# A change to a kernel

A Trainium2 kernel in raw Bass. Each change is traced through the code before it is run; then its result is given, and at the end why.

## The inputs

From the reference program:

~~~python
kernel_name = 'mk_adaln_ffn_d4_seqx_r4_04f6e2'
~~~

The reference program's inputs, by name, type and shape:

~~~text
x: float32 [2, 1024, 256]
itok_B_0_8: int32 [2]
itok_B_0_2: int32 [2]
itok_B_0_30: int32 [2]
itok_B_0_15: int32 [2]
L0_cond_W1: float32 [10, 256, 64]
L0_cond_b1: float32 [10, 64]
L0_cond_W2: float32 [10, 64, 256]
L0_cond_b2: float32 [10, 256]
L0_cond_gamma: float32 [10, 256]
L0_cond_beta: float32 [10, 256]
L0_ffn_Wr: float32 [256, 8]
L0_ffn_br: float32 [8]
L0_ffn_W1: float32 [8, 256, 1024]
L0_ffn_b1: float32 [8, 1024]
L0_ffn_W2: float32 [8, 1024, 256]
L0_ffn_b2: float32 [8, 256]
L1_cond_W1: float32 [256, 64]
L1_cond_b1: float32 [64]
L1_cond_v: float32 [64]
L1_ffn_W1: float32 [8, 256, 1024]
L1_ffn_b1: float32 [8, 1024]
L1_ffn_W2: float32 [8, 1024, 256]
L1_ffn_b2: float32 [8, 256]
L1_ffn_Wr: float32 [256, 8]
L1_ffn_br: float32 [8]
L2_cond_W: float32 [32, 256, 256]
L2_cond_b: float32 [32, 256]
L2_ffn_w_red: float32 [256, 16]
L2_ffn_wg: float32 [8, 16]
L2_ffn_W1: float32 [8, 256, 512]
L2_ffn_b1: float32 [8, 512]
L2_ffn_W2: float32 [8, 512, 256]
L2_ffn_b2: float32 [8, 256]
L3_cond_weight: float32 [16, 256, 256]
L3_cond_bias: float32 [16, 256]
L3_ffn_router_weight: float32 [32, 256]
L3_ffn_e_score_bias: float32 [32]
L3_ffn_gate_up_proj: float32 [32, 256, 256]
L3_ffn_down_proj: float32 [32, 256, 128]
L3_ffn_shared_gate_w: float32 [256, 256]
L3_ffn_shared_up_w: float32 [256, 256]
L3_ffn_shared_down_w: float32 [256, 256]
~~~

## The kernel

This version passes the check below. Parts that the changes do not touch are left out, as marked.

~~~python
import concourse.bass as bass
from concourse import mybir
from contextlib import ExitStack
F32 = mybir.dt.float32
F32R = mybir.dt.float32r
I32 = mybir.dt.int32
ALU = mybir.AluOpType
ACT = mybir.ActivationFunctionType
AX = mybir.AxisListType
P = 128
B, SEQ, D = 2, 1024, 256
NT = B * SEQ // P
TPB = SEQ // P
CH = 512
NC = B * SEQ // CH
TPC = CH // P
# ... lines 17 to 26 left out
E3 = 32
E3S = 34
SPARSE = (1, 2)
BT = 256
BTT = BT // P
BLOCKS = B * SEQ // BT + 8
STEPS = BLOCKS // 2
SCOLS = BLOCKS * BTT
PW = D + 2
NCAR = 2 * TPB
def build(nc, t):
    with ExitStack() as ctx:
        def sb(name, shape, dt=F32):
            return ctx.enter_context(nc.sbuf_tensor(name, shape, dt))
        def sem(name):
            return ctx.enter_context(nc.semaphore(name))
        X = sb("x_tok", [P, NT, D])
# ... lines 44 to 55 left out
        W1l = sb("w1_lo", [P, 2, KD * SUB], F32R)
# ... lines 57 to 61 left out
        SC = sb("scratch", [P, 8, CH])
        G = sb("gates", [P, NT, E3S + 1])
        IO = sb("iota_f32", [P, 64])
        RS16 = sb("reset16", [P, 8 * NT])
        SLOTf = sb("slot_f32", [P, NT])
        SLOT = sb("slot", [P, NT], I32)
        SLO = sb("slot_low", [P, NT], I32)
        SHI = sb("slot_high", [P, NT], I32)
        LANE = sb("lane", [P, P], I32)
# ... lines 71 to 75 left out
        B2B = sb("b2_block", [P, 2, D])
        BLK = [sb(f"blocks{L}", [1, 64], I32) for L in SPARSE]
# ... lines 78 to 81 left out
        ZW = [[x[:, 0:NT * D // 2], x[:, NT * D // 2:]] for x in (Zf, SCf)]
        WB1h, WB1l = (x[:, 0:NT * D].rearrange("p (b n) -> p b n", b=2) for x in (TBh, TBl))
        WB2h, WB2l = (x[:].rearrange("p k n -> p (k n)").rearrange("p (b n) -> p b n", b=2) for x in (TAh, TAl))
        OHL = TBh[:, 0:NT * P].rearrange("p (t j) -> p t j", j=P)
# ... lines 86 to 102 left out
        RW = [GR if L == 2 else 8 if L < 2 else E3 for L in range(4)]
# ... lines 104 to 110 left out
        SM = sb("small", [P, 8, NT])
# ... lines 112 to 124 left out
        RS = SC[:, 7, :]
# ... lines 126 to 149 left out
        s_dve = sem("dve_step")
# ... lines 151 to 194 left out
        s_sub = sem("logits_shifted")
        s_exp = sem("logits_exp")
        s_gate = sem("gates")
# ... lines 198 to 222 left out
        s_used3 = sem("counts3_read")
        s_cnt3p = sem("counts3_ps")
        s_list3 = sem("list3")
        s_zd = sem("z_rows_stored")
# ... lines 227 to 233 stand in the diff
        s_add = sem("added")
        s_w1raw = [[sem(f"w1_raw{L}_{k}") for k in range(2)] for L in SPARSE]
        s_w1hi = [sem(f"w1_hi{L}") for L in SPARSE]
        s_w1sp = [sem(f"w1_split{L}") for L in SPARSE]
        s_w2raw = [[sem(f"w2_raw{L}_{k}") for k in range(2)] for L in SPARSE]
        s_w2hi = [sem(f"w2_hi{L}") for L in SPARSE]
        s_w2sp = [sem(f"w2_split{L}") for L in SPARSE]
        s_bb = [sem(f"b1_block{L}") for L in SPARSE]
        s_xb = [[sem(f"x_block{L}_{k}") for k in range(2)] for L in SPARSE]
# ... lines 243 to 246 left out
        s_yst = [[sem(f"y_stored{L}_{k}") for k in range(2)] for L in SPARSE]
# ... lines 248 to 257 left out
        def _(sp):
            sp.dma_start(IDS[0:1, 0:8], t["ids"]).then_inc(s_ids, 16)
            for c in range(NC):
                sp.dma_start(X[:, c * TPC:(c + 1) * TPC, :],
# ... lines 262 to 264 left out
            lang = [sp.value_load(IDS[0:1, b:b + 1], min_val=0, max_val=9) for b in range(B)]
            for b in range(B):
                sp.dma_start(W1r[:, b * KD * A0:(b + 1) * KD * A0].rearrange("p (k a) -> p k a", k=KD),
                             t["L0_cond_W1"][bass.ds(lang[b], 1), :, :].rearrange("o (k p) a -> p (o k) a", p=P)
                             ).then_inc(s_craw, 16)
                sp.dma_start(W1r[0:A0, 256 + b * D:256 + (b + 1) * D],
                             t["L0_cond_W2"][bass.ds(lang[b], 1), :, :].rearrange("o a d -> a (o d)")
                             ).then_inc(s_craw, 16)
            for b in range(B):
                sp.dma_start(CB0[:, b:b + 1], t["L0_cond_b1"][bass.ds(lang[b], 1), :].rearrange("o a -> a o")
                             ).then_inc(s_cb0, 16)
            for b in range(B):
                for n, name in enumerate(("L0_cond_b2", "L0_cond_gamma", "L0_cond_beta")):
                    sp.dma_start(HF[:, n, b * D:(b + 1) * D],
                                 t[name][bass.ds(lang[b], 1), :].broadcast_to([P, D])).then_inc(s_rows, 16)
            for L, name in enumerate(("L0_ffn_Wr", "L1_ffn_Wr", "L2_ffn_w_red", "L3_router_t")):
                sp.dma_start(Rr[L][:], t[name].rearrange("(k p) e -> p k e", p=P)).then_inc(s_small, 16)
            sp.dma_start(BR[0][:], t["L0_ffn_br"].unsqueeze(0).broadcast_to([P, 8])).then_inc(s_small, 16)
            sp.dma_start(BR[1][:], t["L1_ffn_br"].unsqueeze(0).broadcast_to([P, 8])).then_inc(s_small, 16)
            sp.dma_start(BR[3][:], t["L3_ffn_e_score_bias"].unsqueeze(0).broadcast_to([P, E3])).then_inc(s_small, 16)
# ... lines 285 to 287 left out
            sp.dma_start(CB1[:], t["L1_cond_b1"].unsqueeze(1)).then_inc(s_small, 16)
            sp.dma_start(V1[:], t["L1_cond_v"].unsqueeze(1)).then_inc(s_small, 16)
            sp.dma_start(WG[:, 0:GR], t["L2_ffn_wg"]).then_inc(s_small, 16)
            cat = [sp.value_load(IDS[0:1, 4 + b:5 + b], min_val=0, max_val=31) for b in range(B)]
            emb = [sp.value_load(IDS[0:1, 6 + b:7 + b], min_val=0, max_val=15) for b in range(B)]
            for b in range(B):
                sp.dma_start(CB3[:, b, :], t["L3_cond_b"][:, bass.ds(emb[b], 1), :].rearrange("p o k -> p (o k)")
                             ).then_inc(s_small, 16)
            def sub_weights(L, s):
                if L < 3:
                    sp.dma_start(W1r[:], t[f"L{L}_w1"][bass.ds(s, 1)].rearrange("o p f -> p (o f)")).then_inc(s_wraw[L], 16)
                    sp.dma_start(W2r[:], t[f"L{L}_w2"][bass.ds(s, 1)].rearrange("o p f -> p (o f)")).then_inc(s_wraw[L], 16)
                else:
                    sp.dma_start(W1r[:, 0:KD * D], t["L3_w1"][bass.ds(s, 1)].rearrange("o p f -> p (o f)")
                                 ).then_inc(s_wraw[L], 16)
                    sp.dma_start(W2r[:, 0:D], t["L3_w2"][bass.ds(s, 1)].rearrange("o p f -> p (o f)")
                                 ).then_inc(s_wraw[L], 16)
# ... lines 305 to 321 stand in the diff
                for c in range(NC):
                    sp.wait_ge(done, TPC * (c + 1))
                    sp.dma_start(ZD.rearrange("(t p) d -> p t d", p=P)[:, c * TPC:(c + 1) * TPC, :],
                                 Z[:, c * TPC:(c + 1) * TPC, :]).then_inc(s_zd, 16)
# ... lines 326 to 337 stand in the diff
                    sp.dma_start(W1r[:, b * KD * D:(b + 1) * KD * D].rearrange("p (k d) -> p k d", k=KD),
                                 t["L2_cond_W" if L == 0 else "L3_cond_weight"][bass.ds(row[b], 1), :, :]
                                 .rearrange("o (k p) d -> p (o k) d", p=P)).then_inc(s_craw, 16)
                for k in range(2):
                    sp.wait_ge(s_yst[L][k], steps * (16 * BTT))
# ... lines 343 to 346 left out
                if L == 0:
                    for b in range(B):
                        sp.dma_start(W2r[:, b * D:(b + 1) * D], t["L2_cond_b"][bass.ds(cat[b], 1), :]
                                     .broadcast_to([P, D])).then_inc(s_row, 16)
            for L in range(4):
                sp.wait_ge(s_csplit, L + 1)
                if L == 3:
                    sub_weights(3, E3)
                    sp.wait_ge(s_wsplit[3], 1)
                    sub_weights(3, E3 + 1)
                    sp.wait_ge(s_list3, 1)
                    steps = sp.value_load(L3G[0:1, 63:64], min_val=1, max_val=STEPS3)
                    with sp.Fori(2, E3S) as s:
                        with sp.If(s < steps * 2):
                            e = sp.value_load(L3W[0:1, bass.ds(s, 1)], min_val=0, max_val=E3S - 1)
# ... lines 362 to 375 left out
            for c in range(NC):
                sp.wait_ge(s_yfree[3], steps * (TPC * UPI) + max(0, YC - TPC * (NC - c - 1)))
                sp.dma_start(t["out"].rearrange("b (t p) d -> p (b t) d", p=P)[:, c * TPC:(c + 1) * TPC, :],
                             X[:, c * TPC:(c + 1) * TPC, :]).then_inc(s_out, 16)
            sp.wait_ge(s_out, 16 * NC)
        @block.gpsimd
        def _(gp):
            gp.dma_start(MODEi[:], t["L1_mode"].unsqueeze(0).broadcast_to([P, B])).then_inc(s_mode, 16)
# ... lines 384 to 387 left out
            gp.iota(LANE[:], [[1, P]], base=0, channel_multiplier=0).then_inc(s_const, 1)
# ... lines 389 to 414 left out
            gp.iota(SLOT[:], [[P, NT]], base=1, channel_multiplier=1).then_inc(s_const1, 1)
            gp.iota(TOKG[:], [[P, SCOLS]], base=B * SEQ + 1, channel_multiplier=1).then_inc(s_const1, 1)
            gp.wait_ge(s_rows, 16 * 3 * B)
            for n in range(NT):
                if n % TPC == 0:
                    gp.wait_ge(s_x[n // TPC], 16)
                gp.tensor_tensor(Z[:, n, :], X[:, n, :], HF[:, 0, n // TPB * D:(n // TPB + 1) * D], ALU.add).then_inc(s_xb2, 1)
# ... lines 422 to 427 left out
            def gather(L, i, k):
                q = i * 2 + k
                if i:
                    gp.wait_ge(s_xps[L], q - 1)
                for tt in range(BTT):
                    gp.indirect_dma_start(XB[:, k, tt, :], None, ZD,
                                          bass.IndirectOffsetOnAxis(ap=TOKG[:, q * BTT + tt:q * BTT + tt + 1], axis=0)
                                          ).then_inc(s_xb[L][k], 16)
# ... lines 436 to 445 stand in the diff
                    gp.wait_ge(s_yev[L], BTT * (q + 1) + tt + 1)
                    gp.indirect_dma_start(YD, bass.IndirectOffsetOnAxis(ap=TOKS[:, q * BTT + tt:q * BTT + tt + 1], axis=0),
                                          YB[:, k, tt, :], None).then_inc(s_yst[L][k], 16)
            for L in range(2):
                gp.wait_ge(s_tok, L + 1)
                gp.wait_ge(s_zd, 16 * NC * (L + 1))
                for k in range(2):
                    gather(L, 0, k)
                gp.wait_ge(s_list, L + 1)
                steps = gp.value_load(BLK[L][0:1, 63:64], min_val=1, max_val=STEPS)
# ... lines 456 to 477 stand in the diff
                nc.tensor.matmul(out, lh, rh, start=first, stop=False)
                nc.tensor.matmul(out, lh, rl, start=False, stop=False)
                return nc.tensor.matmul(out, ll, rh, start=False, stop=last)
            def transposes(n, src, ready, then=None):
                for c in range(NC):
# ... lines 483 to 491 left out
                    if then and c:
                        then(c - 1)
                if then:
                    then(NC - 1)
# ... lines 496 to 505 left out
            def logits(L):
                E = RW[L]
                for c in range(NC):
                    pe.wait_ge(s_lts, LT0[L] + c + 1)
                    for j in range(TPC):
                        n = c * TPC + j
                        last = nc.tensor.transpose(PS[:, 4, n * E:(n + 1) * E], LT[0:E, c, j * P:(j + 1) * P],
                                                   ident[0:E, 0:E])
                last.then_inc(s_lg, 1)
            def bias():
                pe.wait_ge(s_gate, 1)
                for n in range(NT):
                    last = nc.tensor.transpose(PS[0:8, 4 + n // TPC, (n % TPC) * P:(n % TPC + 1) * P],
                                               G[:, n, 0:8], ident[:])
                last.then_inc(s_gt, 1)
                pe.wait_ge(s_gts, 1)
                for n in range(NT):
                    if n >= 4:
                        pe.wait_ge(s_bu, n - 3)
                    nc.tensor.matmul(PS[:, 4 + n % 4, 0:D], SC[0:8, 4 + n // TPC, (n % TPC) * P:(n % TPC + 1) * P],
                                     B2[:], start=True, stop=True).then_inc(s_by, 1)
                pe.wait_ge(s_bu, NT)
            def ffn(L, gates):
                fh, fl = FEAT[L]
                def hidden(q, u):
                    s, c = (u // NC) % 2, u % NC
                    for f in range(FB):
                        if f == 0 and c == 0:
                            pe.wait_ge(s_wsplit[L], (q + NC) // NC if isinstance(q, int) else q[0] * 2 + u // NC + 1)
                        if not (isinstance(q, int) and q == 0):
                            pe.wait_ge(s_hhi[L], FB * (q[0] * UPI + u - 1) + f + 1)
                        for k in range(KD):
                            w = slice(k * SUB + f * P, k * SUB + (f + 1) * P)
# ... lines 539 to 542 left out
                def output(i, u):
                    s, c = u // NC, u % NC
                    pe.wait_ge(s_hlo[L], FB * (i * UPI + u + 1))
                    for j in range(TPC):
                        pe.wait_ge(s_yfree[L], TPC * (i * UPI + u) + j + 1)
                        for f in range(FB):
                            tok = slice(j * P, (j + 1) * P)
                            w = slice(f * D, (f + 1) * D)
# ... lines 551 to 564 left out
                    step(i, False)
                step(steps - 1, True)
            def ranks(L):
                pe.wait_ge(s_oh, L + 1)
                nc.tensor.matmul(PS[:, 5, 0:8 * NT], TM[:, 0, :], SC[:, 3, 0:8 * NT], start=True, stop=True)
# ... lines 570 to 577 stand in the diff
            def blocks(L):
                NF = LAYERS[SPARSE[L]][1] // P
                def trans(i, k):
                    first = isinstance(i, int) and i == 0
                    pe.wait_ge(s_xb[L][k], i * (16 * BTT) + 16 * BTT)
                    if not first:
                        pe.wait_ge(s_xlo[L], i * 2 + k - 1)
                    for m in range(KD):
                        for tt in range(BTT):
# ... lines 587 to 589 left out
                def hidden(i, k, first=False):
                    q = i * 2 + k
                    pe.wait_ge(s_xlo[L], q + 1)
                    pe.wait_ge(s_w1sp[L], q + 1)
                    for f in range(NF):
                        if not first or f >= 4:
                            pe.wait_ge(s_hhi[SPARSE[L]], NF * q + f - 3)
                        out = PS[:, f % 4, (f // 4) * BT:(f // 4 + 1) * BT]
                        for m in range(KD):
                            w = slice((m * NF + f) * P, (m * NF + f + 1) * P)
                            last = mm3(out, WB1h[:, k, w], WB1l[:, k, w], XTh[:, k, m, :], XTl[:, k, m, :],
                                       m == 0, m == KD - 1)
                        last.then_inc(s_hps[SPARSE[L]], 1)
                def output(i, k):
                    q = i * 2 + k
                    pe.wait_ge(s_w2sp[L], q + 1)
                    pe.wait_ge(s_hlo[SPARSE[L]], NF // 2 * (q + 1))
                    for j in range(BTT):
                        pe.wait_ge(s_yev[L], BTT * q + j + 1)
                        for f in range(NF):
                            tok = slice((f % 2) * BT + j * P, (f % 2) * BT + (j + 1) * P)
                            w = slice(f * D, (f + 1) * D)
# ... lines 612 to 631 left out
            def ffn3():
                fh, fl = FEAT[3]
                def hidden(i, u, first=False):
                    s, c = (u // NC) % 2, u % NC
                    if c == 0:
                        pe.wait_ge(s_wsplit[3], 1 if first else i * 2 + u // NC + 1)
# ... lines 638 to 681 left out
            transposes("x0", X, lambda c: pe.wait_ge(s_x[c], 16))
# ... lines 683 to 826 left out
        def _(act):
# ... lines 828 to 845 left out
            def ffn(L, gates):
                func = LAYERS[L][2]
                BL = B1[L]
                def unit(i, u, first=False):
                    s, c = (u // NC), u % NC
                    for f in range(FB):
                        if first:
# ... lines 853 to 859 left out
                        act.activation(HF[:, f, :], PS[:, f, :], func, bias=b1)
                        act.activation(HTh[:, u % 2, f, :], PS[:, f, :], func, bias=b1).then_inc(s_hhi[L], 1)
                def step(i, final):
                    n = (2 if final else 3) * FB
                    act.wait_ge(s_hhi[L], FB * (i * UPI + 1))
                    act.activation(BS[:, 0:n], BL[:, bass.ds(i * 2 * FB, n)], ACT.Copy).then_inc(s_b1[L], 1)
# ... lines 866 to 874 left out
            def blocks(L):
                func = LAYERS[SPARSE[L]][2]
                NF = LAYERS[SPARSE[L]][1] // P
                N1 = KD * NF * P
                act.wait_ge(s_list, L + 1)
                steps = act.value_load(BLK[L][0:1, 63:64], min_val=1, max_val=STEPS)
                def weights(i, k):
                    q = i * 2 + k
                    slot = BLK[L][0:1, q:q + 1] if isinstance(q, int) else BLK[L][0:1, bass.ds(q, 1)]
                    e = act.value_load(slot, min_val=0, max_val=7)
                    if not isinstance(q, int):
# ... lines 886 to 891 stand in the diff
                    act.activation(WB1h[:, k, 0:N1], ZW[k][0][:, 0:N1], ACT.Copy).then_inc(s_w1hi[L], 1)
                def xt(i, k):
                    q = i * 2 + k
                    act.wait_ge(s_xps[L], q + 1)
                    if not isinstance(q, int):
                        act.wait_ge(s_hps[SPARSE[L]], NF * (q - 1))
                    act.activation(XTh[:, k].rearrange("p k n -> p (k n)"), PS[:, 6 + k, :], ACT.Copy).then_inc(s_xhi[L], 1)
                def hidden(i, k, first=False):
                    q = i * 2 + k
                    act.wait_ge(s_bb[L], q + 1)
                    for f in range(NF):
                        act.wait_ge(s_hps[SPARSE[L]], NF * q + f + 1)
                        if not first:
                            act.wait_ge(s_hlo[SPARSE[L]], NF // 2 * (q - 1) + f // 2 + 1)
                            act.wait_ge(s_yev[L], BTT * q)
                        b1 = BB[:, k, f:f + 1]
                        part = slice((f % 2) * BT, (f % 2 + 1) * BT)
                        ps = PS[:, f % 4, (f // 4) * BT:(f // 4 + 1) * BT]
                        act.activation(HF[:, f // 2, part], ps, func, bias=b1)
                        act.activation(HTh[:, k, f // 2, part], ps, func,
                                       bias=b1).then_inc(s_hhi[SPARSE[L]], 1)
# ... lines 913 to 918 left out
                with act.Fori(0, STEPS) as i:
                    with act.If(i + 1 < steps):
                        weights(i + 1, 0)
                    with act.If(i < steps):
                        hidden(i, 1)
                    with act.If(i + 1 < steps):
# ... lines 925 to 945 left out
            for c in range(NC):
# ... lines 947 to 953 left out
                act.activation(HTh[0:A0, c % 2, 0, :], PS[0:A0, 4 + c % 2, :], ACT.Relu,
                               bias=CB0[:, b:b + 1]).then_inc(s_chi, 1)
                if c >= 2:
                    act.wait_ge(s_var, c - 1)
                    half = slice((c - 2) * TPB, (c - 1) * TPB)
                    act.activation(SM[:, 0, half], SM[:, 0, half], ACT.Sqrt).then_inc(s_std, 1)
# ... lines 960 to 963 left out
            for c in range(NC):
                act.wait_ge(s_ch, CH0[1] + c + 1)
                act.activation(HF[0:A0, c, :], PS[0:A0, 4 + c % 2, :], ACT.Tanh, bias=CB1[:, 0:1]).then_inc(s_chf, 1)
# ... lines 967 to 979 left out
            def pooled(b, h):
                act.wait_ge(s_den, 2 * b + h + 1)
                for j in range(TPC):
                    n = b * TPB + h * TPC + j
                    act.activation(Z[:, n, :], PS[:, h * TPC + j, 0:D], ACT.Copy, scale=SM[:, 2, n:n + 1]).then_inc(s_z1, 1)
# ... lines 985 to 1000 left out
            def linear_cond(L):
                transposes(f"x{L}", TBhv)
                CB = CB3
                for g in range(KD * NC):
# ... lines 1005 to 1009 left out
                    act.activation(TAh[:, m, c * CH:(c + 1) * CH], PS[:, 4 + g % 4, :], ACT.Identity,
                                   bias=CB[:, c // 2, m:m + 1]).then_inc(s_chi, 1)
# ... lines 1012 to 1016 left out
            act.activation(SM[0:8, 4, 0:1], SM[0:8, 4, 0:1], ACT.Sqrt).then_inc(s_sq, 1)
# ... lines 1018 to 1022 left out
            exps(3, NT * E3)
            ffn3()
        @block.vector
        def _(dve):
            steps_done = [0]
            def link(ins):
                steps_done[0] += 1
                ins.then_inc(s_dve, 1)
                dve.wait_ge(s_dve, steps_done[0])
            def lo(out, full, hi):
                return nc.vector.tensor_tensor(out, full, hi.bitcast(F32), ALU.subtract)
            def transposes(n, dh, dl, chunk=None):
                for g in range(KD * NC) if chunk is None else range(KD * chunk, KD * chunk + KD):
                    c, k = g // KD, g % KD
                    dve.wait_ge(s_thi, TR0[n] + g + 1)
                    lo(dl[:, k, c * CH:(c + 1) * CH], PS[:, g % 4, :], dh[:, k, c * CH:(c + 1) * CH]).then_inc(s_tlo, 1)
            def cond_split(L, parts):
                dve.wait_ge(s_craw, CRAW[L])
                for rows, cols in parts:
                    link(nc.vector.tensor_copy(W1h[0:rows, 1, cols], W1r[0:rows, cols]))
                    last = lo(W1l[0:rows, 1, cols], W1r[0:rows, cols], W1h[0:rows, 1, cols])
                    link(last)
                dve.sem_inc(s_csplit, 1)
            def split_into(L, buf, s, after):
                n1, n2 = (KD * SUB, FB * D) if L < 3 else (KD * D, D)
                dve.wait_ge(s_wraw[L], s * 32 + 32)
                if after is not None:
                    dve.wait_ge(s_yfree[L], TPC + after)
                nc.vector.tensor_copy(W1h[:, buf, 0:n1], W1r[:, 0:n1]).then_inc(s_whi[L], 1)
                nc.vector.tensor_copy(W2h[:, buf, 0:n2], W2r[:, 0:n2]).then_inc(s_whi[L], 1)
                dve.wait_ge(s_whi[L], s * 2 + 1)
# ... lines 1054 to 1060 stand in the diff
                dve.wait_ge(s_lg, L + 1)
                if L < 2:
                    link(nc.vector.tensor_tensor(lg, ps, BR[L][:].unsqueeze(1).broadcast_to([P, NT, E]), ALU.add))
                else:
                    link(nc.vector.tensor_copy(lg, ps))
                link(nc.vector.tensor_reduce(SM[:, 5, :], lg, axis=AX.X, op=ALU.max))
                nc.vector.tensor_tensor(lg, lg, SM[:, 5, :].unsqueeze(2).broadcast_to([P, NT, E]),
                                        ALU.subtract).then_inc(s_sub, 1)
# ... lines 1069 to 1096 stand in the diff
                tot, cum, off = (SC[:, 0, k * ET:(k + 1) * ET] for k in range(3))
                et = "p (e t) -> p e t"
                tmp = SC[:, 2, 0:ET].rearrange("p (t e) -> p t e", e=8)
                cmp = SC[:, 2, ET:ET + 64].rearrange("p (e k) -> p e k", k=8)
                own, upto, even = (SC[:, 2, 256 + 8 * k:264 + 8 * k] for k in range(3))
                dve.wait_ge(s_rank, L + 1)
                link(nc.vector.tensor_copy(tot.rearrange(et, e=8),
                                           PS[:, 5, ET:2 * ET].rearrange("p (t e) -> p e t", e=8)))
                link(nc.vector.tensor_tensor_scan(cum, RS16[:], tot, 0.0, ALU.mult, ALU.add))
                count = cum.rearrange(et, e=8)[:, :, NT - 1:NT]
                link(nc.vector.tensor_scalar(even, IO[:, 0:8], float(BT), None, ALU.mult))
                link(nc.vector.tensor_tensor(cmp, count.broadcast_to([P, 8, 8]),
                                             even.unsqueeze(1).broadcast_to([P, 8, 8]), ALU.is_gt))
                link(nc.vector.tensor_reduce(own, cmp, axis=AX.X, op=ALU.add))
                link(nc.vector.tensor_tensor_scan(upto, ONE[:, 0:8], own, 0.0, ALU.mult, ALU.add))
                link(nc.vector.tensor_tensor(own, upto, own, ALU.subtract))
                link(nc.vector.tensor_tensor(off, cum, tot, ALU.subtract))
                link(nc.vector.scalar_tensor_tensor(off.rearrange(et, e=8), own.unsqueeze(2).broadcast_to([P, 8, NT]),
                                                    float(BT), off.rearrange(et, e=8), ALU.mult, ALU.add))
                link(nc.vector.tensor_tensor(tmp, PS[:, 5, 0:ET].rearrange("p (t e) -> p t e", e=8),
# ... lines 1117 to 1131 stand in the diff
                                             IO[0:1, 0:BLOCKS].unsqueeze(2).broadcast_to([1, BLOCKS, 8]), ALU.is_le))
                link(nc.vector.tensor_reduce(exp, hit, axis=AX.X, op=ALU.add))
                link(nc.vector.tensor_scalar(exp, exp, 7.0, None, ALU.min))
                link(nc.vector.tensor_copy(BLK[L][:, 0:BLOCKS], exp))
                link(nc.vector.tensor_scalar(even[0:1], IO[0:1, 0:8], 2.0, None, ALU.mult))
# ... lines 1137 to 1144 stand in the diff
                link(nc.vector.tensor_single_scalar(EMPTY[:], inv, 0.0, ALU.is_equal))
                link(nc.vector.tensor_tensor(EMPTY[:], EMPTY[:], DUMP[:], ALU.mult))
                link(nc.vector.scalar_tensor_tensor(TOKS[:], inv, -1.0, EMPTY[:], ALU.add, ALU.add))
                dve.sem_inc(s_tok, 1)
            def blocks(L):
                NF = LAYERS[SPARSE[L]][1] // P
                N1, N2 = KD * NF * P, NF * D
                dve.wait_ge(s_list, L + 1)
                steps = dve.value_load(BLK[L][0:1, 63:64], min_val=1, max_val=STEPS)
                def w1_lo(q, k):
                    dve.wait_ge(s_w1hi[L], q + 1)
                    lo(WB1l[:, k, 0:N1], ZW[k][0][:, 0:N1], WB1h[:, k, 0:N1]).then_inc(s_w1sp[L], 1)
                def w2_split(i, k):
                    q = i * 2 + k
                    dve.wait_ge(s_w2raw[L][k], i * 16 + 16)
                    nc.vector.tensor_copy(WB2h[:, k, 0:N2], ZW[k][1][:, 0:N2]).then_inc(s_w2hi[L], 1)
                    dve.wait_ge(s_w2hi[L], q + 1)
                    lo(WB2l[:, k, 0:N2], ZW[k][1][:, 0:N2], WB2h[:, k, 0:N2]).then_inc(s_w2sp[L], 1)
                def x_lo(q, k):
                    dve.wait_ge(s_xhi[L], q + 1)
                    lo(XTl[:, k].rearrange("p k n -> p (k n)"), PS[:, 6 + k, :],
                       XTh[:, k].rearrange("p k n -> p (k n)")).then_inc(s_xlo[L], 1)
                def lows(q, k):
                    for f in range(NF // 2):
                        dve.wait_ge(s_hhi[SPARSE[L]], NF * q + 2 * f + 2)
# ... lines 1170 to 1185 stand in the diff
                        w1_lo(i * 2 + 2, 0)
                    with dve.If(i < steps):
                        w2_split(i, 1)
                        lows(i * 2 + 1, 1)
                    with dve.If(i + 1 < steps):
                        x_lo(i * 2 + 2, 0)
                    with dve.If(i < steps):
                        outputs(i, 0)
                    with dve.If(i + 1 < steps):
                        w1_lo(i * 2 + 3, 1)
# ... lines 1196 to 1198 left out
                    with dve.If(i < steps):
                        outputs(i, 1)
            def add_back(L, n0, dh, dl):
                for c in range(NC + 1):
                    if c < NC:
                        dve.wait_ge(s_x[c], 16 * (L + 2))
                        for n in range(c * TPC, (c + 1) * TPC):
                            nc.vector.scalar_tensor_tensor(X[:, n, :], Z[:, n, :], SM[:, 1, n:n + 1], X[:, n, :],
# ... lines 1207 to 1209 left out
            def bias():
                for n in range(NT):
                    dve.wait_ge(s_by, n + 1)
                    nc.vector.tensor_tensor(X[:, n, :], PS[:, 4 + n % 4, 0:D], X[:, n, :], ALU.add).then_inc(s_bu, 1)
            def ffn(L, gates):
                def lows(i, u, first=False):
                    for f in range(FB):
                        dve.wait_ge(s_hhi[L], f + 1 if first else FB * (i * UPI + u) + f + 1)
                        lo(HTl[:, u % 2, f, :], HF[:, f, :], HTh[:, u % 2, f, :]).then_inc(s_hlo[L], 1)
                def gated(i, u):
                    c = u % NC
                    e = i
                    for j in range(TPC):
                        n = c * TPC + j
                        dve.wait_ge(s_y[L], TPC * (i * UPI + u) + j + 1)
                        nc.vector.scalar_tensor_tensor(X[:, n, :], PS[:, 4 + j, 0:D], G[:, n, bass.ds(e, 1)],
                                                       X[:, n, :], ALU.mult, ALU.add).then_inc(s_yfree[L], 1)
# ... lines 1227 to 1235 left out
                dve.sem_inc(s_yfree[L], TPC)
# ... lines 1237 to 1242 left out
            def ffn3():
                def mid(i, u):
# ... lines 1245 to 1249 left out
                    lo(HTl[:, u % 2, 0, :], HF[:, 2 + u % 2, :], HTh[:, u % 2, 0, :]).then_inc(s_hlo[3], 1)
                def gated(i, u, e):
                    c = u % NC
                    for j in range(TPC):
                        n = c * TPC + j
                        dve.wait_ge(s_y[3], TPC * (i * UPI + u) + j + 1)
                        nc.vector.scalar_tensor_tensor(X[:, n, :], PS[:, 4 + j, 0:D], G[:, n, bass.ds(e, 1)],
                                                       X[:, n, :], ALU.mult, ALU.add).then_inc(s_yfree[3], 1)
                split_into(3, 0, 0, None)
                dve.sem_inc(s_yfree[3], YC)
                dve.sem_inc(s_hm3, 2)
                link(nc.vector.memset(G[:, :, E3:E3S], 1.0))
                link(nc.vector.memset(G[:, :, E3S:E3S + 1], 0.0))
                lg, pr = softmax(3, E3)
                link(nc.vector.tensor_tensor(pr, pr, bc(SM[:, 7, :], E3), ALU.mult))
                link(nc.vector.tensor_tensor(lg, pr, BR[3][:].unsqueeze(1).broadcast_to([P, NT, E3]), ALU.add))
                mid(0, 0)
                for n in range(NT):
                    last = nc.vector.max(SC[:, 4, n * 8:(n + 1) * 8], lg[:, n, :])
                link(last)
                mid(0, 1)
                gated(0, 0, E3)
                split_into(3, 1, 1, YC - TPC)
                bar = SC[:, 4, 0:NT * 8].rearrange("p (t e) -> p t e", e=8)[:, :, TOP_K - 1:TOP_K].broadcast_to([P, NT, E3])
                eq = SC[:, 2, :].rearrange("p (t e) -> p t e", e=E3)
                run = SC[:, 3, :].rearrange("p (t e) -> p t e", e=E3)
                gt = SC[:, 5, :].rearrange("p (t e) -> p t e", e=E3)
# ... lines 1277 to 1283 stand in the diff
                nc.vector.tensor_reduce(SC[:, 6, 0:E3], run.rearrange("p t e -> p e t"), axis=AX.X,
                                        op=ALU.add).then_inc(s_cnt3, 1)
                dve.wait_ge(s_cnt3, 1)
                mid(0, 2)
                gated(0, 1, E3)
                link(nc.vector.tensor_tensor(run, run, pr, ALU.mult))
                link(nc.vector.tensor_reduce(SM[:, 5, :], run, axis=AX.X, op=ALU.add))
                link(nc.vector.tensor_scalar(SM[:, 6, :], SM[:, 5, :], 1e-12, None, ALU.max))
                link(nc.vector.reciprocal(SM[:, 7, :], SM[:, 6, :]))
                link(nc.vector.tensor_tensor(G[:, :, 0:E3], run, bc(SM[:, 7, :], E3), ALU.mult))
                mid(0, 3)
                gated(0, 2, E3)
                mid(0, 4)
                gated(0, 3, E3)
                used, place, val = (SC[0:1, 7, 64 * k:64 * k + E3] for k in range(3))
                wl, gl, inuse = (SC[0:1, 7, 192 + 64 * k:192 + 64 * k + E3S] for k in range(3))
                num = SC[0:1, 7, 384:385]
                hit = Z[0:1, 0:5, :].rearrange("p a c -> p (a c)")[:, 0:E3S * E3].rearrange("p (i e) -> p i e", e=E3)
                dve.wait_ge(s_cnt3p, 1)
                link(nc.vector.tensor_single_scalar(used, PS[0:1, 5, 0:E3], 0.0, ALU.is_gt))
                dve.sem_inc(s_used3, 1)
                link(nc.vector.tensor_tensor_scan(place, ONE[0:1, 0:E3], used, 0.0, ALU.mult, ALU.add))
                link(nc.vector.tensor_scalar(num, place[:, E3 - 1:E3], 2.0, None, ALU.add))
                link(nc.vector.tensor_tensor(place, place, used, ALU.subtract))
                link(nc.vector.tensor_scalar(place, place, 2.0, None, ALU.add))
                link(nc.vector.tensor_tensor(val, used, IO[0:1, 0:E3], ALU.mult))
                link(nc.vector.tensor_tensor(hit, IO[0:1, 0:E3S].unsqueeze(2).broadcast_to([1, E3S, E3]),
                                             place.unsqueeze(1).broadcast_to([1, E3S, E3]), ALU.is_equal))
                link(nc.vector.tensor_tensor(hit, hit, val.unsqueeze(1).broadcast_to([1, E3S, E3]), ALU.mult))
                link(nc.vector.tensor_reduce(wl, hit, axis=AX.X, op=ALU.add))
                link(nc.vector.tensor_scalar(wl[:, 0:2], IO[0:1, 0:2], float(E3), None, ALU.add))
                mid(0, 5)
                gated(0, 4, E3 + 1)
# ... lines 1317 to 1355 left out
            def adapter_lo(c):
                dve.wait_ge(s_chi, CHI0[0] + c + 1)
                lo(HTl[0:A0, c % 2, 0, :], HF[0:A0, 3, :], HTh[0:A0, c % 2, 0, :]).then_inc(s_clo, 1)
            def variances(b):
                bs = slice(b * TPB, (b + 1) * TPB)
                dve.wait_ge(s_aggr, (b + 1) * TPB)
                nc.vector.tensor_scalar(SM[:, 0, bs], MV[:, bs, 1], LN_EPS, None, ALU.add).then_inc(s_var, 1)
# ... lines 1363 to 1391 left out
            for L in range(4):
                link(nc.vector.tensor_copy(Rh[L][:], Rr[L][:]))
                lo(Rl[L][:], Rr[L][:], Rh[L][:]).then_inc(s_rsplit, 1)
# ... lines 1395 to 1397 left out
            lg, pr = softmax(0, 8)
# ... lines 1399 to 1415 left out
            nc.vector.tensor_tensor(G[:, :, 0:8], term, pr, ALU.mult).then_inc(s_gate, 1)
# ... lines 1417 to 1419 left out
            dve.sem_inc(s_clo, 1)
# ... lines 1421 to 1424 left out
            dve.sem_inc(s_xr, 1)
# ... lines 1426 to 1501 left out
            def carry_out(b):
                row = SC[0:NCAR, 2 * b:2 * b + 2, :].rearrange("p a (t j) -> p (a t) j", j=P)
                dve.wait_ge(s_sc_sb, B)
                nc.vector.scalar_tensor_tensor(E2a.rearrange("p (t j) -> p t j", j=P), row, CM[:, b, 3:4],
                                               M2[:].unsqueeze(2).broadcast_to([NCAR, TPB, P]),
                                               ALU.subtract, ALU.max).then_inc(s_e2a, 1)
            def weights_lo(b, h):
                dve.wait_ge(s_phi, 2 * b + h + 1)
                lo(HTl[:, b, h, :], HF[:, h, :], HTh[:, b, h, :]).then_inc(s_plo, 1)
            def normalize(b, h):
                dve.wait_ge(s_pmm, 2 * b + h + 1)
                bs = slice(b * TPB + h * TPC, b * TPB + (h + 1) * TPC)
                link(nc.vector.tensor_tensor(SM[:, 4, bs], PS[:, h * TPC:(h + 1) * TPC, D], SM[:, 3, bs], ALU.mult))
                nc.vector.reciprocal(SM[:, 2, bs], SM[:, 4, bs]).then_inc(s_den, 1)
            scans(0)
            for b in range(B):
# ... lines 1518 to 1521 left out
                lo(E1l[:, b], E1a[:, b], E1h[:, b]).then_inc(s_e1l, 1)
# ... lines 1523 to 1526 left out
                lo(CARl[:, b, :], PS[0:NCAR, 7, 0:PW], CARh[:, b, :]).then_inc(s_carl, 1)
                dve.wait_ge(s_e2h, b + 1)
                lo(E2l[:, b], E2a, E2h[:, b]).then_inc(s_e2l, 1)
                weights_lo(b, 1)
                if b + 1 < B:
                    scans(b + 1)
                normalize(b, 0)
# ... lines 1534 to 1540 stand in the diff
                add_back(1, f"x{L}", TBhv, TBlv)
                for g in range(KD * NC):
                    c, m = g // KD, g % KD
                    dve.wait_ge(s_chi, CHI0[L] + g + 1)
                    lo(TAl[:, m, c * CH:(c + 1) * CH], HF[:, g % 4, :], TAh[:, m, c * CH:(c + 1) * CH]).then_inc(s_clo, 1)
            link(nc.vector.tensor_tensor(WG[:, GR:2 * GR], WG[:, 0:GR], WG[:, 0:GR], ALU.mult))
            nc.vector.tensor_reduce(SM[0:8, 4, 0:1], WG[:, GR:2 * GR], axis=AX.X, op=ALU.add).then_inc(s_ss, 1)
            cond_split(2, [(P, slice(0, B * KD * D))])
# ... lines 1549 to 1555 left out
            transposes("z2", TAh, TAl)
            dve.wait_ge(s_sq, 1)
            link(nc.vector.tensor_scalar(SM[0:8, 4, 1:2], SM[0:8, 4, 0:1], 1e-4, None, ALU.max))
            link(nc.vector.reciprocal(SM[0:8, 4, 2:3], SM[0:8, 4, 1:2]))
            nc.vector.tensor_scalar(WG[:, 2 * GR:3 * GR], WG[:, 0:GR], SM[0:8, 4, 2:3], None, ALU.mult).then_inc(s_wgn, 1)
# ... lines 1561 to 1567 stand in the diff
def kernel(**inputs):
    import numpy as np
    import concourse.bacc as bacc
    from concourse.bass_utils import run_bass_kernel_spmd
    a = {k: np.asarray(v) for k, v in inputs.items()}
# ... lines 1573 to 1580 left out
    for L, (E, F, _) in enumerate(LAYERS):
        w1, w2 = a[f"L{L}_ffn_W1"], a[f"L{L}_ffn_W2"]
        if L in SPARSE:
            ins[f"L{L}_w1"] = w1.reshape(E, KD, P, F).transpose(0, 2, 1, 3).reshape(E, P, KD * F)
            ins[f"L{L}_w2"] = w2.reshape(E, F // P, P, D).transpose(0, 2, 1, 3).reshape(E, P, F // P * D)
            ins[f"L{L}_b1_t"] = a[f"L{L}_ffn_b1"].reshape(E * F // P, P).T
            continue
        ins[f"L{L}_w1"] = w1.reshape(E, KD, P, F // SUB, SUB).transpose(0, 3, 2, 1, 4).reshape(-1, P, KD * SUB)
        ins[f"L{L}_w2"] = w2.reshape(E, F // SUB, FB, P, D).transpose(0, 1, 3, 2, 4).reshape(-1, P, FB * D)
        ins[f"L{L}_b1_t"] = a[f"L{L}_ffn_b1"].reshape(E * F // P, P).T
# ... lines 1591 to 1607 left out
~~~

## The check

Each version is built for the chip and then run in the instruction-level simulator with its race detector on. The run must end, and the outputs must be finite and agree with the reference within bounds. A version can fail by a data race, a semaphore race, a deadlock, NaN or inf, wrong values, a read of memory that it has not written, or a refusal by the build. The simulator fills memory that was never written with NaN and refuses most reads of bytes that still belong to an earlier tile. The race detector takes semaphore waits and drains, with what follows from them, as order. Queue order serves between TensorE's matmuls and transposes, except in the row-tile case below; on another engine it does not order a compute instruction's write after an earlier compute instruction's read, whatever the distance. It also counts as data races, when nothing orders them, two engines on one PSUM bank and 32-partition quadrant, reads included; two matmuls from different row tiles of one tiling mode into one bank and quadrant; and two Pool instructions in which different Q7 cores both read or both write the same 16 partitions, the cores being counted from each operand's start partition. A wait on an engine's compute instruction covers its earlier compute instructions. Most reads of SBUF or PSUM bytes last written under another tensor's name are refused, padding included.

## Change 1, to the kernel above

~~~diff
--- before.py
+++ after.py
@@ -227,7 +227,8 @@
         s_inv = sem("slots_onehot")
         s_invp = sem("slot_tokens_ps")
         s_tok = sem("slot_tokens")
-        s_b2 = [sem(f"b2_block{L}") for L in SPARSE]
+        s_b2 = [[sem(f"b2_block{L}_{k}") for k in range(2)] for L in SPARSE]
+        s_yb = [sem(f"y_buffer{L}") for L in SPARSE]
         s_oh = sem("onehot")
         s_rank = sem("ranks")
         s_list = sem("block_list")
@@ -305,17 +306,18 @@
             def block_weights(L):
                 F = LAYERS[SPARSE[L]][1]
                 w1, w2 = t[f"L{SPARSE[L]}_w1"], t[f"L{SPARSE[L]}_w2"]
-                def load(i, k):
+                def expert(i, k):
                     q = i * 2 + k
-                    first = isinstance(i, int)
-                    e = sp.value_load(BLK[L][0:1, q:q + 1] if first else BLK[L][0:1, bass.ds(q, 1)],
-                                      min_val=0, max_val=7)
-                    if not first:
-                        sp.wait_ge(s_w1sp[L], q - 1)
+                    return sp.value_load(BLK[L][0:1, q:q + 1] if isinstance(q, int) else BLK[L][0:1, bass.ds(q, 1)],
+                                         min_val=0, max_val=7)
+                def load_w1(i, k, e):
+                    if not isinstance(i, int):
+                        sp.wait_ge(s_w1sp[L], i * 2 + k - 1)
                     sp.dma_start(ZW[k][0][:, 0:KD * F], w1[bass.ds(e, 1)].rearrange("o p f -> p (o f)")
                                  ).then_inc(s_w1raw[L][k], 16)
-                    if not first:
-                        sp.wait_ge(s_w2sp[L], q - 1)
+                def load_w2(i, k, e):
+                    if not isinstance(i, int):
+                        sp.wait_ge(s_w2sp[L], i * 2 + k - 1)
                     sp.dma_start(ZW[k][1][:, 0:KD * F], w2[bass.ds(e, 1)].rearrange("o p f -> p (o f)")
                                  ).then_inc(s_w2raw[L][k], 16)
                 done = s_z1 if L == 0 else s_z2
@@ -326,12 +328,19 @@
                 sp.wait_ge(s_list, L + 1)
                 steps = sp.value_load(BLK[L][0:1, 63:64], min_val=1, max_val=STEPS)
                 sp.wait_ge(s_zd, 16 * NC * (L + 1))
-                load(0, 0)
-                load(0, 1)
+                first = [expert(0, k) for k in range(2)]
+                load_w1(0, 0, first[0])
+                for k in range(2):
+                    sp.wait_ge(s_xb[L][k], 16 * BTT)
+                load_w1(0, 1, first[1])
+                for k in range(2):
+                    load_w2(0, k, first[k])
                 with sp.Fori(0, STEPS) as i:
                     with sp.If(i + 1 < steps):
                         for k in range(2):
-                            load(i + 1, k)
+                            e = expert(i + 1, k)
+                            load_w1(i + 1, k, e)
+                            load_w2(i + 1, k, e)
                 sp.wait_ge(s_xps[L], steps * 2)
                 row = cat if L == 0 else emb
                 for b in range(B):
@@ -436,10 +445,11 @@
             def bias(L, i, k):
                 q = i * 2 + k
                 e = gp.value_load(BLK[L][0:1, q:q + 1], min_val=0, max_val=7)
-                if i:
-                    gp.wait_ge(s_yst[L][k], 16 * BTT * i)
                 gp.dma_start(B2B[:, k, :], t[f"L{SPARSE[L]}_ffn_b2"][bass.ds(e, 1), :].broadcast_to([P, D])
-                             ).then_inc(s_b2[L], 16)
+                             ).then_inc(s_b2[L][k], 16)
+            def buffer_left(L, i, k):
+                gp.wait_ge(s_yst[L][k], 16 * BTT * i)
+                gp.sem_inc(s_yb[L], 1)
             def scatter(L, i, k):
                 q = i * 2 + k
                 for tt in range(BTT):
@@ -456,22 +466,29 @@
                 with gp.If(steps > 1):
                     for k in range(2):
                         gather(L, 1, k)
-                bias(L, 0, 0)
+                for k in range(2):
+                    bias(L, 0, k)
+                gp.sem_inc(s_yb[L], 2)
                 for i in range(STEPS):
                     if i + 2 < STEPS:
                         with gp.If(steps > i + 2):
                             gather(L, i + 2, 0)
                     with gp.If(steps > i):
-                        bias(L, i, 1)
+                        if i:
+                            buffer_left(L, i, 1)
                         scatter(L, i, 0)
-                    if i + 2 < STEPS:
-                        with gp.If(steps > i + 2):
-                            gather(L, i + 2, 1)
                     if i + 1 < STEPS:
                         with gp.If(steps > i + 1):
                             bias(L, i + 1, 0)
+                            if i + 2 < STEPS:
+                                with gp.If(steps > i + 2):
+                                    gather(L, i + 2, 1)
+                            buffer_left(L, i + 1, 0)
                     with gp.If(steps > i):
                         scatter(L, i, 1)
+                    if i + 1 < STEPS:
+                        with gp.If(steps > i + 1):
+                            bias(L, i + 1, 1)
         @block.tensor
         def _(pe):
             def mm3(out, lh, ll, rh, rl, first, last):
@@ -570,8 +587,9 @@
                 nc.tensor.matmul(PS[:, 5, 8 * NT:16 * NT], ONE[:], SC[:, 3, 0:8 * NT],
                                  start=True, stop=True).then_inc(s_rank, 1)
             def slot_tokens(L):
-                pe.wait_ge(s_inv, L + 1)
                 for n in range(NT):
+                    if n % TPC == 0:
+                        pe.wait_ge(s_inv, (1 + NC) * L + n // TPC + 2)
                     last = nc.tensor.matmul(PS[:, 5, 16 * NT:16 * NT + SCOLS], OHL[:, n, :], OHH[:, n, :],
                                             start=n == 0, stop=n == NT - 1)
                 last.then_inc(s_invp, 1)
@@ -886,6 +904,8 @@
                         act.wait_ge(s_hhi[SPARSE[L]], NF * (q - 1))
                         act.wait_ge(s_bb[L], q)
                     act.activation(BB[:, k, 0:NF], B1[SPARSE[L]][:, bass.ds(e * NF, NF)], ACT.Copy).then_inc(s_bb[L], 1)
+                    if isinstance(q, int) and q == 1:
+                        return
                     if not isinstance(q, int):
                         act.wait_ge(s_hps[SPARSE[L]], NF * (q - 1))
                     act.wait_ge(s_w1raw[L][k], i * 16 + 16)
@@ -1054,7 +1074,7 @@
                 lo(W1l[:, buf, 0:n1], W1r[:, 0:n1], W1h[:, buf, 0:n1])
                 dve.wait_ge(s_whi[L], s * 2 + 2)
                 lo(W2l[:, buf, 0:n2], W2r[:, 0:n2], W2h[:, buf, 0:n2]).then_inc(s_wsplit[L], 1)
-            def softmax(L, E, meanwhile=None):
+            def softmax(L, E, meanwhile=None, then=None):
                 lg = SC[:, 0, 0:NT * E].rearrange("p (t e) -> p t e", e=E)
                 pr = SC[:, 1, 0:NT * E].rearrange("p (t e) -> p t e", e=E)
                 ps = PS[:, 4, 0:NT * E].rearrange("p (t e) -> p t e", e=E)
@@ -1069,28 +1089,34 @@
                 if meanwhile:
                     dve.wait_ge(s_sub, L + 1)
                     meanwhile(lg)
+                if then:
+                    then()
                 dve.wait_ge(s_exp, L + 1)
                 link(nc.vector.tensor_reduce(SM[:, 6, :], pr, axis=AX.X, op=ALU.add))
                 link(nc.vector.reciprocal(SM[:, 7, :], SM[:, 6, :]))
                 return lg, pr
             def bc(col, E):
                 return col.unsqueeze(2).broadcast_to([P, NT, E])
-            def running(E):
-                link(nc.vector.memset(RS, 1.0))
-                link(nc.vector.memset(RS.rearrange("p (t e) -> p t e", e=E)[:, :, 0:1], 0.0))
-                link(nc.vector.tensor_tensor_scan(SC[:, 3, 0:NT * E], RS[:, 0:NT * E], SC[:, 2, 0:NT * E],
+            def resets(rs, E):
+                link(nc.vector.memset(rs, 1.0))
+                link(nc.vector.memset(rs.rearrange("p (t e) -> p t e", e=E)[:, :, 0:1], 0.0))
+            def running(rs, E):
+                link(nc.vector.tensor_tensor_scan(SC[:, 3, 0:NT * E], rs, SC[:, 2, 0:NT * E],
                                                   0.0, ALU.mult, ALU.add))
             def top1(L):
                 eq = SC[:, 2, 0:NT * 8].rearrange("p (t e) -> p t e", e=8)
                 run = SC[:, 3, 0:NT * 8].rearrange("p (t e) -> p t e", e=8)
+                resets(SC[:, 3, 256:256 + NT * 8], 8)
                 def choose(lg):
                     link(nc.vector.tensor_single_scalar(eq, lg, 0.0, ALU.is_equal))
-                    running(8)
+                    running(SC[:, 3, 256:256 + NT * 8], 8)
                     link(nc.vector.scalar_tensor_tensor(run, run, 1.0, eq, ALU.is_equal, ALU.mult))
                     dve.sem_inc(s_oh, 1)
-                lg, pr = softmax(L, 8, choose)
+                softmax(L, 8, choose, lambda: order(L - 1))
+                pr = SC[:, 1, 0:NT * 8].rearrange("p (t e) -> p t e", e=8)
                 link(nc.vector.tensor_tensor(pr, pr, bc(SM[:, 7, :], 8), ALU.mult))
-                nc.vector.tensor_tensor(G[:, :, 0:8], run, pr, ALU.mult).then_inc(s_gate, 1)
+                link(nc.vector.tensor_tensor(G[:, :, 0:8], run, pr, ALU.mult))
+                link(nc.vector.tensor_reduce(SM[:, 1, :], G[:, :, 0:8], axis=AX.X, op=ALU.add))
             def order(L):
                 ET = 8 * NT
                 pick = SC[:, 3, 0:ET].rearrange("p (t e) -> p t e", e=8)
@@ -1117,15 +1143,18 @@
                                              off.rearrange("p (e t) -> p t e", e=8), ALU.add))
                 link(nc.vector.tensor_tensor(tmp, tmp, pick, ALU.mult))
                 link(nc.vector.tensor_reduce(SLOTf[:], tmp, axis=AX.X, op=ALU.add))
-                link(nc.vector.tensor_scalar(SLOTf[:], SLOTf[:], -1.0, None, ALU.add))
-                link(nc.vector.tensor_copy(SLOT[:], SLOTf[:]))
+                link(nc.vector.tensor_scalar(SLOT[:], SLOTf[:], -1.0, None, ALU.add))
                 nc.vector.tensor_single_scalar(SHI[:], SLOT[:], 7, ALU.arith_shift_right)
                 link(nc.vector.tensor_single_scalar(SLO[:], SLOT[:], P - 1, ALU.bitwise_and))
-                high = SC[:, 1, 0:NT * SCOLS].rearrange("p (t j) -> p t j", j=SCOLS)
-                nc.vector.tensor_tensor(OHL, LANE[:].unsqueeze(1).broadcast_to([P, NT, P]), bc(SLO[:], P), ALU.is_equal)
+                high = SC[:, 0, 0:NT * SCOLS].rearrange("p (t j) -> p t j", j=SCOLS)
                 link(nc.vector.tensor_tensor(high, LANE[:, 0:SCOLS].unsqueeze(1).broadcast_to([P, NT, SCOLS]),
                                              bc(SHI[:], SCOLS), ALU.is_equal))
                 nc.vector.tensor_tensor(OHH, high, bc(ID[:], SCOLS), ALU.mult).then_inc(s_inv, 1)
+                for c in range(NC):
+                    n = slice(c * TPC, (c + 1) * TPC)
+                    nc.vector.tensor_tensor(OHL[:, n, :], LANE[:].unsqueeze(1).broadcast_to([P, TPC, P]),
+                                            SLO[:, n].unsqueeze(2).broadcast_to([P, TPC, P]),
+                                            ALU.is_equal).then_inc(s_inv, 1)
                 hit = SC[0:1, 2, 288:288 + BLOCKS * 8].rearrange("p (b e) -> p b e", e=8)
                 exp = SC[0:1, 2, 424:424 + BLOCKS]
                 link(nc.vector.tensor_tensor(hit, upto[0:1].unsqueeze(1).broadcast_to([1, BLOCKS, 8]),
@@ -1137,8 +1166,8 @@
                 link(nc.vector.tensor_scalar(even[0:1], even[0:1], upto[0:1, 7:8], None, ALU.is_lt))
                 link(nc.vector.tensor_reduce(exp[:, 0:1], even[0:1], axis=AX.X, op=ALU.add))
                 nc.vector.tensor_copy(BLK[L][:, 63:64], exp[:, 0:1]).then_inc(s_list, 1)
-                dve.wait_ge(s_gate, SPARSE[L] + 1)
-                link(nc.vector.tensor_reduce(SM[:, 1, :], G[:, :, 0:8], axis=AX.X, op=ALU.add))
+            def slot_tokens(L):
+                ET = 8 * NT
                 inv = PS[:, 5, 2 * ET:2 * ET + SCOLS]
                 dve.wait_ge(s_invp, L + 1)
                 nc.vector.tensor_scalar(TOKG[:], inv, -1.0, 0.0, ALU.add, ALU.max)
@@ -1170,16 +1199,19 @@
                         lo(HTl[:, k, f, :], HF[:, f, :], HTh[:, k, f, :]).then_inc(s_hlo[SPARSE[L]], 1)
                 def outputs(i, k):
                     q = i * 2 + k
-                    dve.wait_ge(s_b2[L], 16 * 2 * (i + 1))
+                    dve.wait_ge(s_yb[L], q + 1)
+                    dve.wait_ge(s_b2[L][k], 16 * (i + 1))
                     for j in range(BTT):
                         dve.wait_ge(s_y[SPARSE[L]], BTT * q + j + 1)
                         nc.vector.tensor_tensor(YB[:, k, j, :], PS[:, 4 + j, 0:D], B2B[:, k, :], ALU.add).then_inc(s_yev[L], 1)
                 dve.sem_inc(s_yev[L], BTT)
                 w1_lo(0, 0)
                 x_lo(0, 0)
+                dve.wait_ge(s_w1raw[L][1], 16)
+                nc.vector.tensor_copy(WB1h[:, 1, 0:N1], ZW[1][0][:, 0:N1]).then_inc(s_w1hi[L], 1)
+                w1_lo(1, 1)
                 w2_split(0, 0)
                 lows(0, 0)
-                w1_lo(1, 1)
                 x_lo(1, 1)
                 with dve.Fori(0, STEPS) as i:
                     with dve.If(i + 1 < steps):
@@ -1277,7 +1309,8 @@
                 nc.vector.tensor_tensor(gt, lg, bar, ALU.is_gt)
                 link(nc.vector.tensor_tensor(eq, lg, bar, ALU.is_equal))
                 link(nc.vector.tensor_reduce(SM[:, 5, :], gt, axis=AX.X, op=ALU.add))
-                running(E3)
+                resets(RS, E3)
+                running(RS, E3)
                 link(nc.vector.tensor_tensor(run, run, bc(SM[:, 5, :], E3), ALU.add))
                 link(nc.vector.scalar_tensor_tensor(run, run, float(TOP_K), eq, ALU.is_le, ALU.mult))
                 link(nc.vector.tensor_tensor(run, run, gt, ALU.add))
@@ -1534,7 +1567,7 @@
                 normalize(b, 1)
             transposes("z1", TAh, TAl)
             top1(1)
-            order(0)
+            slot_tokens(0)
             blocks(0)
             def linear_cond(L):
                 cond_split(L, [(P, slice(0, B * KD * D))])
@@ -1561,7 +1594,7 @@
             dve.wait_ge(s_wgt, 1)
             nc.vector.tensor_copy(WGT[:], PS[0:GR, 5, 0:8]).then_inc(s_wgs, 1)
             top1(2)
-            order(1)
+            slot_tokens(1)
             blocks(1)
             linear_cond(3)
             ffn3()
~~~

### Trace

1. Hunks in order.
- Semaphores: `s_b2` becomes one per layer and buffer; `s_yb` is new.
- SP block loads: `load` is split into `expert`, `load_w1` and `load_w2`. The first fill of `ZW[1][0]` waits for `s_xb`.
- Pool `bias`: the wait on `s_yst` moves to `buffer_left`, which raises `s_yb`.
- Pool loop: reordered, with two biases up front and `s_yb` raised by 2.
- PE `slot_tokens`: waits on `s_inv` per group of four tiles.
- ACT `weights`: returns early at q = 1.
- DVE `softmax`: a `then` call before the `s_exp` wait. `running` is split. `top1` runs `order(L - 1)` as `then`.
- DVE `order`: `high` moves from `SC[:, 1]` to `SC[:, 0]`, and OHL is written in four parts. The tail becomes `slot_tokens`.
- DVE `blocks`: waits on `s_yb` and `s_b2[L][k]`, and copies `WB1h[:, 1]` itself.
- `ffn3`: `resets` then `running`. The two `order` calls become `slot_tokens`.

2. `s_b2` and `s_yb`. Bias (0,0) and (0,1) give each `s_b2[L][k]` 16. Before outputs(1,0), bias(1,0) gives 32, and the wait is `16 * (i + 1)` = 32. `s_yb` starts at 2, so q = 0 and q = 1 pass. For q = 2 the wait is 3, raised by `buffer_left(L, 1, 0)` after `s_yst[L][0]` reaches 16 * BTT = 32, that is, after scatter(0,0) landed. For q = 3 it is 4, from `buffer_left(L, 1, 1)` in trip 1. In the last trip, i = 7, the bias for i + 1 is not issued. With steps = 1 the start value of 2 serves both outputs.

3. Can bias(i+1, 0) overwrite B2B[:, 0] while DVE still reads it? scatter(i, 0) comes first on Pool and waits `s_yev` to `BTT * (q + 1) + tt + 1`. At q = 0, tt = 1 that is 4, which with the initial BTT = 2 means both output adds finished. The bias follows on the same sequencer. bias(i+1, 1) follows scatter(i, 1) likewise, so the removed `s_yst` wait loses nothing for B2B. It still guards YB through `s_yb`.

4. `s_inv`. Per layer, OHH gives 1 and the four OHL parts give 4, total 5. PE waits 2, 3, 4, 5 for L = 0 at n = 0, 4, 8, 12, and 7, 8, 9, 10 for L = 1. All increments come from DVE in order, so the counts agree.

5. SP loads. `ZW[1]` views SC, whose rows 0 to 3 form `ZW[1][0]`. `pr` in `SC[:, 1]` is now read after `s_list` rises. Could the load overwrite it? `load_w1(0, 1)` waits `s_xb[L][k]` at 32, the gathers wait `s_tok`, and DVE raises `s_tok` in `slot_tokens(0)`, after `top1` has ended with linked instructions. That closes it. `load_w1(0, 0)` writes the Z half only after `s_zd`.

6. `resets(SC[:, 3, 256:384], 8)`. The region lies past `run` at 0:128, and PE's `ranks` reads `SC[:, 3, 0:128]` only. All writes are linked. `running` gets a 128-wide reset vector matching 8 * 16.

7. `then` in `softmax` needs the lifetime of `lg`. `lg = SC[:, 0, 0:NT * E]` is `SC[:, 0, 0:128]`. The subtract into `lg` raises `s_sub`. ACT's `exps` body is left out, but the printed code fixes its role: `s_sub` is "logits_shifted", `s_exp` is "logits_exp", and DVE reduces `pr` in `SC[:, 1]` after `s_exp`, while `choose(lg)` reads the shifted logits in between. So the exponential takes `SC[:, 0, 0:128]` to `SC[:, 1, 0:128]`, and `s_exp` marks its read finished.

8. What does DVE write before that wait now? `choose` writes `SC[:, 2]` and `SC[:, 3]`, then `order(0)` starts. Its names: `tot, cum, off = (SC[:, 0, k * ET:(k + 1) * ET] for k in range(3))` with ET = 128, so `tot` is `SC[:, 0, 0:128]`, exactly `lg`. The first instruction after `dve.wait_ge(s_rank, L + 1)` is the copy into `tot`. `high`, 16 * 32 = 512 elements, later covers all of `SC[:, 0]`.

9. Does `s_rank` order that copy after ACT's read? `ranks` waits only `s_oh`, raised by DVE's `dve.sem_inc(s_oh, 1)` in `choose`, then runs two matmuls. `s_sub` orders ACT after the subtract, and `s_exp` is the return path. The chain DVE → PE → DVE passes ACT nowhere in the printed lines. PE's calls between `logits` and `ranks` are partly left out, so an unseen wait is possible, but nothing printed suggests one. In the earlier version `order(0)` ran after `softmax` had waited on `s_exp`, which covered these bytes. The write to `tot` is therefore a write after an unordered read on another engine. In time the Exp may well finish first, since two matmuls intervene, so values need not be wrong; the order is still missing.

10. Was `high` moved to protect `pr`? Yes: `SC[:, 1]` is live during `order`, and `SC[:, 0]` avoids that. It does not help `lg`. `high` overwrites `off` and `cum` only after their linked readers, so on DVE itself the order holds.

11. `s_w1hi`. For q = 1 DVE now raises it, and ACT raises it for q = 0 and q = 2. `w1_lo(1, 1)` waits 2. Can ACT's q = 2 increment arrive first? It waits `s_hhi` and `s_hps` at NF, `s_bb`, and `s_w1raw[0]` at 32. The load for q = 2 waits `s_w1sp` at 1, from `w1_lo(0, 0)`. PE's hidden(0,0) needs `s_w1sp` 1 and `s_xlo` 1. None of these includes DVE's copy for q = 1. So the wait for 2 could be met by either increment, a possible semaphore race, with ACT's prologue lines left out. It occurs in `blocks(0)`, after step 9.

12. Others. `SLOT` as a direct int output of `tensor_scalar` with a float source stays on DVE in SBUF and yields whole numbers. The `SM[:, 1, :]` reduction is linked after G. The wait `s_gate` for L ≥ 1 is removed together with its increments; PE's `bias` waits for 1, still raised in layer 0. PSUM bank 5 reads still follow `s_rank` and `s_invp`. `OHL` is printed as part of TBh, shared with `WB1h[:, 0]`; the ACT prologue that guards it is left out and unchanged.

13. Weighing. The earliest fault is the write of `tot` over `lg` in `order(0)`, called inside `softmax(1)` before `s_exp`; it is missing order on every schedule as printed. The `s_w1hi` mixture comes later. The forecast is a data race between ACT's exponential read and DVE's copy on `SC[:, 0, 0:128]`.

Verdict before the run: it fails with a data race (chance of passing: 12 in 100).

### Result

The version failed with a data race.

~~~text
RaceCondition: Single-core race (core 0)
WRITE(scratch) without proper synchronization with prior op READ(scratch) which is Activation instruction #619, but this WRITE is only synchronized with Activation instructions through #618.
Prior Instruction I-7063 : ACT Activation wait:S[logits_shifted]>=2 out=[dt.float32@scratch_set+512:[[4096, 128], [1, 128]]] in=[dt.float32@scratch_set:[[4096, 128], [1, 128]], 0, 1, 0] func=ActivationFunctionType.Exp  update:S[logits_exp]++1
Current Instruction I-9110 : DVE TensorCopy wait:S[ranks]>=1 out=[dt.float32@scratch_set:[[4096, 128], [1, 128]]] in=[dt.float32@ps_set+2688:[[4096, 128], [1, 8], [8, 16]]]  update:S[dve_step]++1
~~~

## Trying a fix

Step 9 found it: DVE I-9110, after `ranks`>=1, copies `tot` over `SC[:, 0, 0:128]`, which ACT I-7063 (#619) reads; DVE covers ACT only through #618. Waiting `s_exp` before `then()` also protects against `high`. Step 11's likely `s_w1hi` race is mended by linking DVE's copy.

~~~diff
--- before.py
+++ after.py
@@ -1090,7 +1090,7 @@
                     dve.wait_ge(s_sub, L + 1)
                     meanwhile(lg)
+                dve.wait_ge(s_exp, L + 1)
                 if then:
                     then()
-                dve.wait_ge(s_exp, L + 1)
                 link(nc.vector.tensor_reduce(SM[:, 6, :], pr, axis=AX.X, op=ALU.add))
                 link(nc.vector.reciprocal(SM[:, 7, :], SM[:, 6, :]))
@@ -1209,6 +1209,7 @@
                 x_lo(0, 0)
                 dve.wait_ge(s_w1raw[L][1], 16)
-                nc.vector.tensor_copy(WB1h[:, 1, 0:N1], ZW[1][0][:, 0:N1]).then_inc(s_w1hi[L], 1)
-                w1_lo(1, 1)
+                link(nc.vector.tensor_copy(WB1h[:, 1, 0:N1], ZW[1][0][:, 0:N1]))
+                dve.sem_inc(s_w1hi[L], 1)
+                lo(WB1l[:, 1, 0:N1], ZW[1][0][:, 0:N1], WB1h[:, 1, 0:N1]).then_inc(s_w1sp[L], 1)
                 w2_split(0, 0)
                 lows(0, 0)
~~~

`s_exp` at L + 1 covers the Exp read before `order` writes row 0, and Exp needs only `s_sub`, so no cycle forms. `s_w1hi` keeps its totals, but no wait for 2 can be met by ACT's block 2; block 3 loads only after `s_w1sp` reaches 2. The remaining risk is another hidden fault around left-out prologues or the reordered `ZW` and `OHL` uses. Chance of passing: 77 in 100.

The patched version passed the check.

The run confirms both hunks together (simulator only, not run on a chip); neither was tested alone, so the likely `s_w1hi` race stays unproven, resting partly on left-out ACT lines. The patch cures the row 0 reuse. It gives up overlapping `order(L - 1)` with the Exp, though `order` still precedes the `SM` reductions. To keep more overlap, `tot`, `cum` and `off` could take `SC[:, 0, 128:512]`, with the `s_exp` wait before `high`; that variant was not run.

## Why change 1 failed

The deciding rule is in the Trainium skill's overview page, "Trainium Architecture — The Big Picture": engines synchronize only through semaphores, and unsynchronized access to the same memory is a real hazard. Before the change, `order(0)` ran after `top1(1)`, whose `softmax` had already waited `s_exp`.

For `s_w1hi`, a wait for at least a count races with an increment it did not count when that increment is ordered neither after the wait nor after the counted ones. Before the change ACT alone raised `s_w1hi`, so its queue ordered the increments.

On a chip a late Exp would read counts instead of logits; whether timing allows it is not run.

The trace in hindsight. The forecast of the trace was right. Steps 7 to 9 decided it, and they hold. Step 7 inferred the unseen body of `exps`, and step 9 left open an unseen PE wait; the message settles both.

Step 11's doubt about `w1_lo(1, 1)` waiting for 2 on `s_w1hi` was never reported by a run, because the failing run stopped earlier. The patched version does not have that wait: `link` orders DVE's copy before `lo`, and `dve.sem_inc(s_w1hi[L], 1)` keeps the totals for the later waits.

To carry over. When a block is moved ahead of a semaphore wait, list every scratch range it writes and check that any engine still reading or writing that range is ordered before it in some other way, such as another wait. Moving one buffer out of the way, as `high` was for `pr`, does not free the row it moves into. When a second engine begins to raise a semaphore, check each wait on it for increments that could stand in for the intended one.
